# A change to a kernel

A Trainium2 kernel in raw Bass. Each change is traced through the code before it is run; then its result is given, and at the end why.

## The inputs

From the reference program:

~~~python
kernel_name = 'mk_gnn_preln_d4_gnn_r32_d20f0c'
~~~

The reference program's inputs, by name, type and shape:

~~~text
x: float32 [3125, 64]
src: int32 [53125]
dst: int32 [53125]
edge_attr_16: float32 [53125, 16]
edge_attr_64: float32 [53125, 64]
edge_attr_9: float32 [53125, 9]
edge_type_8: int32 [53125]
L0_gnn_W1: float32 [136, 64]
L0_gnn_b1: float32 [64]
L0_gnn_W2: float32 [64, 64]
L0_gnn_b2: float32 [64]
L1_gnn_W: float32 [64, 256]
L1_gnn_W_edge: float32 [16, 256]
L1_gnn_att_src: float32 [4, 64]
L1_gnn_att_dst: float32 [4, 64]
L1_gnn_att_edge: float32 [4, 64]
L1_gnn_bias: float32 [256]
L1_gnn_Wp: float32 [256, 64]
L1_gnn_bp: float32 [64]
L1_gnn_gamma: float32 [64]
L1_gnn_beta: float32 [64]
L2_gnn_W: float32 [64, 64]
L2_gnn_b: float32 [64]
L3_gnn_Wq: float32 [64, 128]
L3_gnn_Cqk: float32 [64, 9, 128]
L3_gnn_Cv: float32 [64, 9, 128]
L3_gnn_k_w1: float32 [64, 64]
L3_gnn_k_b1: float32 [64]
L3_gnn_k_w2: float32 [64, 128]
L3_gnn_k_b2: float32 [128]
L3_gnn_v_w1: float32 [64, 64]
L3_gnn_v_b1: float32 [64]
L3_gnn_v_w2: float32 [64, 128]
L3_gnn_v_b2: float32 [128]
L3_gnn_W_out: float32 [128, 64]
L3_gnn_W_self: float32 [64, 64]
L3_gnn_gamma: float32 [64]
L3_gnn_beta: float32 [64]
~~~

## The kernel

This version passes the check below. Parts that the changes do not touch are left out, as marked.

~~~python
from contextlib import ExitStack
import concourse.bass as bass
from concourse import mybir
F32 = mybir.dt.float32
BF16 = mybir.dt.bfloat16
I32 = mybir.dt.int32
ALU = mybir.AluOpType
ACT = mybir.ActivationFunctionType
AX = mybir.AxisListType
N = 3125
D = 64
E = 53125
PN = 125
NJ = N // PN
W = 128
# ... lines 16 to 21 left out
NW = N + W
REL = 8
EPS = 1e-5
# ... lines 25 to 29 left out
class Chain:
    def __init__(self, eng, sem):
        self.eng, self.sem, self.n = eng, sem, 0
    def mark(self, ins):
        self.n += 1
        ins.then_inc(self.sem, 1)
    def link(self, ins):
        self.mark(ins)
        self.eng.wait_ge(self.sem, self.n)
class LoopChain:
    def __init__(self, eng, sem, i, steps, done=0):
        self.eng, self.sem, self.at, self.k, self.steps = eng, sem, i * steps, done, steps
    def link(self, ins):
        self.mark(ins)
        self.eng.wait_ge(self.sem, self.at + self.k)
    def mark(self, ins):
        self.k += 1
        ins.then_inc(self.sem, 1)
    def done(self):
        assert self.k == self.steps, (self.k, self.steps)
def rounds(n, k):
    return [(a, min(k, n - a)) for a in range(0, n, k)]
def build(nc, A, out):
    with ExitStack() as ctx:
        def sb(name, shape, dt=F32):
            return ctx.enter_context(nc.sbuf_tensor(name, shape, dt))
        layer = ExitStack()
        sems = []
        def tmp(name, shape, dt=F32):
            return layer.enter_context(nc.sbuf_tensor(name, shape, dt))
        def sem(name):
            sems.append(nc.alloc_semaphore(name=name))
            return sems[-1]
# ... lines 63 to 69 left out
        psum = ctx.enter_context(nc.psum_tensor("psum", [128, 8 * 512], F32))
        bank = [psum[:, b * 512:(b + 1) * 512] for b in range(8)]
        X = sb("X", [PN, NJ, D])
        H = sb("H", [PN, NJ, D])
        HT_all = sb("HT", [128, N])
        HT = HT_all[0:D, :]
        acc = sb("acc", [128, 3, NW])
        ident = sb("ident", [128, 128])
# ... lines 78 to 86 left out
        st = sb("st", [PN, 8, NJ])
        cnt = sb("cnt", [PN, NJ])
# ... lines 89 to 109 left out
        node_cols = lambda v: v[:, 0:N].rearrange("c (p j) -> c j p", j=NJ)
        def ln_relu_steps(c, s_var, s_std, n, dst=H, src=X, relu=True, XC=None):
            dve = c.eng
            bc = lambda r: st[:, r, :].unsqueeze(2).to_broadcast([PN, NJ, D])
            c.link(dve.tensor_reduce(st[:, 0, :], src[:], AX.X, ALU.add))
            c.link(dve.tensor_scalar(st[:, 1, :], st[:, 0, :], -1.0 / D, None, ALU.mult))
            c.link(dve.tensor_tensor(XC[:], src[:], bc(1), ALU.add))
            c.link(dve.tensor_tensor(dst[:], XC[:], XC[:], ALU.mult))
            c.link(dve.tensor_reduce(st[:, 2, :], dst[:], AX.X, ALU.add))
            dve.tensor_scalar(st[:, 3, :], st[:, 2, :], 1.0 / D, EPS, ALU.mult, ALU.add).then_inc(s_var, 1)
            dve.wait_ge(s_std, n)
            c.link(dve.reciprocal(st[:, 5, :], st[:, 4, :]))
            c.link(dve.tensor_tensor(dst[:], XC[:], bc(5), ALU.mult))
            if relu:
                c.link(dve.tensor_scalar(dst[:], dst[:], 0.0, None, ALU.max))
        def ln_part(c, J, n, s_var, s_std, src, XC, sq, dst):
            dve = c.eng
            width = J.stop - J.start
            bc = lambda r: st[:, r, J].unsqueeze(2).to_broadcast([PN, width, D])
# ... lines 129 to 140 left out
        def ln_std_step(act, s_var, s_std, n):
            act.wait_ge(s_var, n)
            act.activation(st[:, 4, :], st[:, 3, :], ACT.Sqrt).then_inc(s_std, 1)
        def transpose_steps(pe, s_t, s_free, src=H):
            for r, (j0, n) in enumerate(rounds(NJ, 4)):
                if r >= 2:
                    pe.wait_ge(s_free, r - 1)
                for j in range(n):
                    last = pe.transpose(bank[r % 2][0:D, j * PN:(j + 1) * PN], src[:, j0 + j, :], ident[0:PN, 0:PN])
                last.then_inc(s_t, 1)
        def transposed_copy_steps(act, s_t, s_free, dst=HT):
# ... lines 152 to 209 left out
        ER = 4
# ... lines 211 to 216 left out
        one = tmp("one0", [128, UT, 128])
# ... lines 218 to 227 left out
        XC = one[0:PN, 0:NJ, 0:D]
        R0 = rounds(NJ, 4)
        NB = 6
        HALVES = [(slice(0, 12), 3), (slice(12, NJ), len(R0))]
# ... lines 232 to 237 left out
            def _(pool):
                pool.memset(w2x[:], 0.0).then_inc(c_pool, 1)
                pool.memset(wre[:], 0.0).then_inc(c_pool, 1)
                pool.memset(ident[:], 0.0).then_inc(c_pool, 1)
                pool.iota(iota_i[:], [[1, 128]], 0, 0).then_inc(c_pool, 1)
                pool.iota(iota_pi[:], [[0, 1]], 0, 1).then_inc(c_pool, 1)
                pool.wait_ge(c_pool, 5)
                pool.affine_select(out=ident[:], in_=ident[:], compare_op=ALU.not_equal, fill=1.0, base=0,
                                   pattern=[[-1, 128]], channel_multiplier=1).then_inc(c_pool, 1)
                pool.affine_select(out=w2x[:, D:D + 6], in_=w2x[:, D:D + 6], compare_op=ALU.not_equal, fill=1.0,
                                   base=-D, pattern=[[-1, 6]], channel_multiplier=1).then_inc(c_zero, 1)
                pool.memset(re[:], 0.0).then_inc(e0_ones, 1)
                pool.memset(msg[:, :, :, D:D + 1], 1.0).then_inc(e0_ones, 1)
                pool.wait_ge(l_i, 48)
                pool.wait_ge(n0_oa, len(PARTS) * 16)
                gather_program(ga, pool, TA, D, e0_g, e0_pre)
# ... lines 254 to 445 left out
            def _(pe):
                for r, (j0, n) in enumerate(rounds(NJ, 4)):
                    if r >= 2:
                        pe.wait_ge(m0_f, r - 1)
                    for j in range(n):
                        last = pe.matmul(bank[r % 2][0:PN, j * 128:j * 128 + MS], node_cols(acc[0:MS, 0])[:, j0 + j, :],
                                         w2x[:], start=True, stop=True)
                    last.then_inc(m0_m, 1)
            @block.vector
            def _(dve):
                c = Chain(dve, m0_dve)
                c.link(dve.tensor_tensor(X[:], X[:], H[:], ALU.add))
                for r, (j0, n) in enumerate(rounds(NJ, 4)):
                    dve.wait_ge(m0_m, r + 1)
                    P = bank[r % 2][0:PN, 0:n * 128].rearrange("p (j f) -> p j f", j=n)
                    c.mark(dve.tensor_tensor(X[:, j0:j0 + n, :], X[:, j0:j0 + n, :], P[:, :, 0:D], ALU.add))
                    c.mark(dve.tensor_copy(cnt[:, j0:j0 + n], P[:, :, D]))
                    c.mark(dve.tensor_copy(loop_a[:, j0:j0 + n, :], P[:, :, D + 1:D + 5]))
                    c.mark(dve.tensor_scalar(selfs[:, j0:j0 + n], P[:, :, D + 5], 1.0, None, ALU.max))
                    dve.wait_ge(m0_dve, c.n)
                    dve.sem_inc(m0_f, 1)
# ... lines 467 to 494 left out
            sems_of["bank"] = psum_bank
# ... lines 496 to 510 left out
            c.link(dve.tensor_tensor_scan(f1[0:R, :], pen[0:R, 0:128], S["bank"][0:R, 0:128], -BIG, ALU.add, ALU.max))
# ... lines 512 to 515 left out
            c.link(dve.tensor_copy(crow[:, 0:heads, 1:SG + 1], S["bank"][0:1, 256:256 + R].rearrange("p (h t) -> p h t", h=heads)))
# ... lines 517 to 523 left out
            c.link(dve.tensor_copy(ccol[0:R, :], S["bank"][0:R, 384:385]))
            c.link(dve.tensor_tensor_scan(f1[0:R, :], pen[0:R, 0:128], S["bank"][0:R, 0:128], ccol[0:R, 0:1], ALU.add, ALU.max))
# ... lines 526 to 536 left out
        def softmax_pe_0(pe, S, q, heads, scores=am):
# ... lines 538 to 587 left out
        def bf16_operands(act, S, i, k, Dw, ob, one, s_one, s_done):
# ... lines 589 to 595 left out
            act.activation(ob[:, k % 2, :], one[:, k * GT:(k + 1) * GT, :].rearrange("p t n -> p (t n)"), ACT.Copy).then_inc(s_done, 1)
# ... lines 597 to 604 left out
        with nc.Block() as block:
            @block.sync
            def _(sp):
                sp.wait_ge(k_d, 1)
                sp.dma_start(lastr[:, 1:NT + 1], A["dst"][W - 1:W, :]).then_inc(k_l, 16)
# ... lines 610 to 652 left out
            def _(dve):
                c = Chain(dve, k_d)
                c.mark(dve.memset(lastr[:, 0:1], -2))
                c.mark(dve.memset(pen[:], 0.0))
                c.mark(dve.memset(prow[:], -BIG))
                c.mark(dve.tensor_copy(dst_f[:], dst_i[:]))
                dve.wait_ge(k_l, 16)
                c.mark(dve.tensor_tensor(pl[:], lastr[:, 1:NT + 1], lastr[:, 0:NT], ALU.is_equal))
                c.link(dve.tensor_tensor(ql[:], base_i[0:1, :], lastr[:, 0:NT], ALU.is_equal))
                c.mark(dve.tensor_scalar(pl[:], pl[:], -1.0, BIG, ALU.add, ALU.mult))
                c.mark(dve.tensor_scalar(ql[:], ql[:], -1.0, BIG, ALU.add, ALU.mult))
        WD = 4 * 64
        wsd = sb("wsd", [D, 2, 4])
        wst = sb("wst", [128, 2, D])
        biasc = sb("biasc", [128, 2])
        biasb = sb("biasb", [128, 2, PN])
        cb = sb("cb", [PN, D])
        bpb = sb("bpb", [PN, D])
        gamma = sb("gamma", [PN, D])
        beta = sb("beta", [PN, D])
# ... lines 673 to 690 left out
        XC = tmp("n1_XC", [PN, NJ, D])
        with nc.Block() as block:
            @block.gpsimd
            def _(pool):
                pool.memset(zb[:], 0.0).then_inc(n1_z, 1)
                pool.memset(wT[:], 0.0).then_inc(n1_w, 1)
                pool.memset(acc[:, 0:2, :], 0.0).then_inc(n1_sums, 1)
                pool.wait_ge(n1_dve, 8)
                pool.tensor_copy(trow[:, :, 0:D], H[:]).then_inc(n1_row, 1)
            @block.sync
            def _(sp):
                sp.dma_start(gw[:], A["L1_gnn_W"]).then_inc(n1_l, 16)
                sp.dma_start(att[:, 0], A["L1_gnn_att_src"].rearrange("h c -> (h c)").unsqueeze(0).partition_broadcast(D)).then_inc(n1_l, 16)
                sp.dma_start(att[:, 1], A["L1_gnn_att_dst"].rearrange("h c -> (h c)").unsqueeze(0).partition_broadcast(D)).then_inc(n1_l, 16)
                sp.dma_start(wp[:], A["L1_gnn_Wp"].rearrange("(g p) o -> p g o", g=2)).then_inc(n1_l, 16)
                sp.dma_start(bpb[:], A["L1_gnn_bp"].partition_broadcast(PN)).then_inc(n1_l, 16)
                sp.dma_start(gamma[:], A["L1_gnn_gamma"].partition_broadcast(PN)).then_inc(n1_l, 16)
                sp.dma_start(beta[:], A["L1_gnn_beta"].partition_broadcast(PN)).then_inc(n1_l, 16)
# ... lines 709 to 711 left out
                sp.dma_start(T1W[N:NW, :], zb[:]).then_inc(n1_o, 16)
# ... lines 713 to 716 left out
                sp.dma_start(T1W[0:N, :].rearrange("(p j) f -> p j f", p=PN), dwb[:]).then_inc(n1_o, 16)
# ... lines 718 to 756 left out
            def _(act):
                act.activation(shared[:], selfs[:], ACT.Ln).then_inc(n1_ln, 1)
                ln_std_step(act, n1_var, n1_std, 1)
                transposed_copy_steps(act, n1_t, n1_tc)
            @block.tensor
            def _(pe):
                pe.wait_ge(n1_l, 8 * 16)
                for g in range(2):
                    last = pe.transpose(bank[4][:, g * D:(g + 1) * D], gw[:, g * 128:(g + 1) * 128], ident[0:D, 0:D])
                last.then_inc(n1_pw, 1)
                pe.wait_ge(n1_dve, 8)
                transpose_steps(pe, n1_t, n1_tc)
                pe.wait_ge(n1_dve, 12)
                pe.wait_ge(n1_tc, len(rounds(NJ, 4)))
                for j in range(NJ):
                    last = pe.matmul(bank[6][0:PN, j * 8:(j + 1) * 8], HT[:, j * PN:(j + 1) * PN],
                                     wsd[:].rearrange("k a h -> k (a h)"), start=True, stop=True)
                last.then_inc(n1_m, 1)
                pe.wait_ge(n1_dve, 16)
                for g in range(2):
                    pe.matmul(bank[5][:, g * D:(g + 1) * D], wT[:, g, :], wp[:, g, :], start=True, stop=True)
                for g in range(2):
                    last = pe.matmul(bank[7][0:PN, 0:D], biasb[:, g, :], wp[:, g, :], start=(g == 0), stop=(g == 1))
                last.then_inc(n1_pw, 1)
# ... lines 781 to 802 left out
        HALF = CT // 2
# ... lines 804 to 806 left out
        one = HT_all[:, 0:OR * GT * 128].rearrange("p (t n) -> p t n", n=128)
# ... lines 808 to 814 left out
        same = tmp("same", [128, 129])
# ... lines 816 to 849 left out
        with nc.Block() as block:
            @block.gpsimd
            def _(pool):
                for g in range(G):
                    if g >= RG:
                        pool.wait_ge(e1_spec, g - RG + 1)
                    for t in range(GT):
                        pool.indirect_dma_start(ga[:, ring(g) + t, :], None, T1, bass.IndirectOffsetOnAxis(
                            ap=src_i[:, g * GT + t:g * GT + t + 1], axis=0)).then_inc(e1_g[g % RG], 16)
            @block.sync
            def _(sp):
# ... lines 861 to 867 left out
                sp.dma_start(last_i[:, 1:NT + 1], A["dst"][W - 1:W, :].partition_broadcast(128)).then_inc(e1_rows, 16)
# ... lines 869 to 881 left out
            def _(act):
# ... lines 883 to 900 left out
                def exponents(c):
                    act.wait_ge(e1_x, c + 1)
                    act.activation(wt, wt, ACT.Exp).then_inc(e1_e, 1)
                    act.activation(tiny[:, 2:3], tiny[:, 1:2], ACT.Exp).then_inc(e1_f0, 1)
                def back_on_edges(c):
# ... lines 906 to 908 left out
                    act.activation(ex1[:, c % 2, :], lt[:, 0:128], ACT.Copy).then_inc(e1_ex, 1)
# ... lines 910 to 922 left out
            def _(pe):
                def logits(g):
                    pe.wait_ge(e1_oT, g + 1)
                    pe.wait_ge(e1_w[g % UG], (g // UG + 1) * 64)
                    half, tiles = divmod(g * GT, HALF)
                    if tiles == 0 and half >= 2:
                        pe.wait_ge(e1_half, half - 1)
# ... lines 930 to 954 left out
                def logits_in_rows(c):
# ... lines 956 to 959 left out
                    pe.transpose(lt[:, 128:256], lg[:, 1, :], ident[:]).then_inc(e1_T, 1)
# ... lines 961 to 970 left out
                def weights_on_edges(c):
                    pe.wait_ge(e1_ab, c + 1)
                    pe.transpose(lt[:, 0:128], ab, ident[:]).then_inc(e1_B, 1)
# ... lines 974 to 999 left out
            def _(dve):
# ... lines 1001 to 1013 left out
                def link(ins):
                    k.mark(ins)
                    if len(todo) > 1:
                        add_next()
                    dve.wait_ge(e1_c, k.n)
# ... lines 1019 to 1045 left out
                def half_logits(half):
                    dve.wait_ge(e1_P, (half + 1) * (HALF // GT))
# ... lines 1048 to 1148 left out
                def hold(c):
# ... lines 1150 to 1152 left out
                    link(dve.tensor_tensor(ratio[:], held[:].unsqueeze(1).to_broadcast([4, 2, D]),
                                             rodd[:].unsqueeze(2).to_broadcast([4, 2, D]), ALU.mult))
                    dve.sem_inc(e1_fix, 1)
                def settle(c, start):
                    dve.wait_ge(e1_own, c)
                    dve.wait_ge(e1_acc, acc_n[0])
                    a = acc[:, 0:2, bass.ds(start, 1)]
                    k.link(dve.tensor_tensor(a, a, rb[:, 66:68].unsqueeze(2), ALU.add))
                def weigh(g):
                    c, t0 = g // CG, g % CG * GT
                    dve.wait_ge(e1_ex, c + 1)
                    if g % CG == 0:
                        if c >= 2:
                            dve.wait_ge(e1_spec, (c - 1) * CG)
                        dve.tensor_tensor(hrow(exs[:, c % 2, :]), hrow(ex1[:, c % 2, :]),
                                          spec[:, c * CT:(c + 1) * CT].unsqueeze(1).to_broadcast([128, 4, CT]), ALU.mult).then_inc(e1_exs, 1)
# ... lines 1169 to 1172 left out
                    for t in range(0, GT, n):
                        y = ga[:, ring(g) + t:ring(g) + t + n, 0:D].unsqueeze(2).to_broadcast([128, n, 4, D])
                        last = dve.tensor_tensor(wy[:, g % YR, t:t + n], y, w[:, t:t + n, :].unsqueeze(3).to_broadcast([128, n, 4, D]),
# ... lines 1176 to 1180 left out
                for x in range(G + SPEC + 1):
                    c = x // CG - 1
                    soft = 0 <= c < NC
                    if 0 <= x - SPEC < G:
                        todo.extend((x - SPEC, t, b) for t, b in enumerate(starts))
# ... lines 1186 to 1203 left out
                        carried_ratios(c)
                    if 0 <= x - WEIGH < G:
                        weigh(x - WEIGH)
                    if x % CG == 7 and soft and c:
                        hold(c)
                    while todo:
                        add_next()
                    if 0 <= x + 1 - SPEC < G:
# ... lines 1212 to 1271 stand in the diff
        dis = sb("dis", [PN, NJ])
        F = 128
        w1kv = sb("w1kv", [128, F])
        b1kv = sb("b1kv", [F, 1])
        w2kv = sb("w2kv", [F, 2 * F])
# ... lines 1277 to 1335 stand in the diff
        e2_o = [sem(f"e2_o{k}") for k in range(ER)]
        e2_pad, e2_one, e2_S, e2_acc, e2_H, e2_h, e2_W, e2_v, e2_sp = [sem("e2_" + x) for x in
            ("pad", "one", "S", "acc", "H", "h", "W", "v", "sp")]
        ga = tmp("ga2", [128, UT, D])
        one = tmp("one2", [128, UT, 128])
        ef = tmp("ef", [128, ER, GT * W])
        hid = tmp("hid", [F, 2, GT * W])
        wkvo = tmp("wkvo", [128, ER, GT * 2 * F])
        kvp = lambda k: psum[:, (4 + k % 2 * 2) * 512:(6 + k % 2 * 2) * 512]
# ... lines 1345 to 1350 stand in the diff
                def body(i, k):
                    g = i * UG + k
# ... lines 1353 to 1358 stand in the diff
                    sp.wait_ge(e2_o[slot], NI * UG // ER * 16)
            @block.tensor
            def _(pe):
                def networks(i, k):
                    g = i * UG + k
                    pe.wait_ge(e2_h, g + 1)
                    wait(pe, e2_v, g - 1)
                    for t in range(GT):
                        last = pe.matmul(kvp(k)[:, t * 256:(t + 1) * 256], hid[:, k % 2, t * 128:(t + 1) * 128], w2kv[:],
                                         start=True, stop=True)
                    last.then_inc(e2_W, 1)
                def body(i, k):
# ... lines 1371 to 1373 left out
                    pe.matmul(bank[2 + k % 2][:], w1kv[:], ef[:, k % ER, :], start=True, stop=True).then_inc(e2_H, 1)
                    if before(i, k):
                        networks(*before(i, k))
                    pe.wait_ge(e2_one, g + 1)
                    pe.wait_ge(e2_g[k], i * 64 + 64)
                    wait(pe, e2_acc, (g - 1) * GT)
                    for t in range(GT):
                        pair = k * GT + t // 2 * 2
# ... lines 1382 to 1387 stand in the diff
            @block.scalar
            def _(act):
                def body(i, k):
                    g = i * UG + k
                    act.wait_ge(e2_H, g + 1)
                    wait(act, e2_W, g - 1)
                    act.activation(hid[:, k % 2, :], bank[2 + k % 2][:], ACT.Relu, bias=b1kv[:, 0:1]).then_inc(e2_h, 1)
                    if back(i, k, 2):
                        store(*back(i, k, 2))
                def store(i, k):
                    g = i * UG + k
# ... lines 1399 to 1404 stand in the diff
            @block.vector
            def _(dve):
                def with_bias(i, k):
                    g = i * UG + k
                    dve.wait_ge(e2_W, g + 1)
                    if back(i, k, ER):
                        dve.wait_ge(e2_o[k % ER], i * (UG // ER * 16) + (k // ER) * 16)
                    dve.tensor_tensor(wkvo[:, k % ER, :].rearrange("p (t f) -> p t f", t=GT),
                                      kvp(k).rearrange("p (t f) -> p t f", t=GT),
                                      b2kv[:].unsqueeze(1).to_broadcast([128, GT, 2 * F]), ALU.add).then_inc(e2_v, 1)
                def add_sums(i, k):
# ... lines 1416 to 1418 left out
                    for t, b in enumerate(starts):
                        wait(dve, e2_acc, g * GT + t)
                        half = slice(t % 2 * D, t % 2 * D + D)
                        a = acc[half, 0, bass.ds(b, W)]
                        dve.tensor_tensor(a, a, bank[k % 2][half, t * 128:(t + 1) * 128], ALU.add).then_inc(e2_acc, 1)
                def body(i, k):
                    g = i * UG + k
                    wait(dve, e2_S, g - 7)
                    one_hot_ring_step(one, dve, i, k, e2_one)
# ... lines 1428 to 1434 stand in the diff
        layer.close()
        m2_m, m2_f, m2_dve, m2_x, m2_q = [sem("m2_" + x) for x in ("m", "f", "dve", "x", "q")]
        NZ = 5
        wq = sb("wq", [D, F])
        ckv = sb("ckv", [128, NZ, 2 * F])
        w_out = sb("w_out", [F, D])
        w_self = sb("w_self", [D, D])
# ... lines 1442 to 1444 left out
        XX = dram("XX", [N, 2 * D])
        QW = dram("QW", [N, F])
        n3_l, n3_p, n3_dve, n3_var, n3_std, n3_t, n3_tc, n3_q, n3_qc, n3_ox, n3_oq, n3_h, n3_x = [sem("n3_" + x) for x in
            ("l", "p", "dve", "var", "std", "t", "tc", "q", "qc", "ox", "oq", "h", "x")]
        NL3 = 9
        R3 = rounds(NJ, 4)
        HALVES = [(slice(0, 12), 3), (slice(12, NJ), len(R3))]
        PARTS = [(0, 3), (3, 5), (5, 7)]
        J_of = lambda part: slice(R3[part[0]][0], sum(R3[part[1] - 1]))
# ... lines 1454 to 1460 left out
        (e3_one, e3_oa, e3_X, e3_z, e3_wq, e3_V, e3_ev, e3_s, e3_S, e3_acc, e3_M, e3_Mx, e3_i, e3_pad) = [
            sem("e3_" + x) for x in
            ("one", "oa", "X", "z", "wq", "V", "ev", "s", "S", "acc", "M", "Mx", "i", "pad")]
# ... lines 1464 to 1468 left out
        ga = tmp("ga3", [128, GR * GT, F])
        one = tmp("one3", [128, OR * GT, 128])
        wkv = tmp("wkv", [128, 2, GT, 2 * F])
        shb = tmp("shb", [128, 2, NZ, GT * W])
        z = tmp("z", [128, 2, NZ, GT * W])
        vw = tmp("vw", [128, UT, F])
        tab = vw[0:PN, 0:NJ, :]
        nodes = z[0:PN].rearrange("p a z e -> p (a z e)")
        XC = nodes[:, 0:NJ * D].rearrange("p (j f) -> p j f", j=NJ)
        yn = nodes[:, NJ * D:2 * NJ * D].rearrange("p (j f) -> p j f", j=NJ)
# ... lines 1479 to 1484 left out
        M3 = spare[:, 0:2 * GT * F].rearrange("p (a t f) -> p a t f", a=2, t=GT)
        kt = spare[:, 2 * GT * F:3 * GT * F]
        qg = acc[:, 2, 0:QR * GT * F].rearrange("p (t f) -> p t f", f=F)
        fac_cols = bank[7][:, 416:448]
        kv_of = lambda k: psum[:, (2 + k % 2 * 2) * 512:(4 + k % 2 * 2) * 512].rearrange("p (t f) -> p t f", t=GT)
        sums_of = lambda half: bank[1] if half else bank[6]
# ... lines 1491 to 1500 left out
        with nc.Block() as block:
            @block.gpsimd
            def _(pool):
# ... lines 1504 to 1521 left out
                pool.wait_ge(n3_ox, len(HALVES) * 16)
# ... lines 1523 to 1535 left out
            def _(sp):
                def weights_load(i, k):
                    g = i * UG + k
                    wait(sp, e3_ev, (g - 1) * 2)
                    sp.dma_start(wkv[:, k % 2].rearrange("p t f -> p (t f)"),
                                 WKV[:, bass.ds(g * GT * 2 * F, GT * 2 * F)]).then_inc(e3_n[k % 2], 16)
                def harmonics_load(i, k):
# ... lines 1543 to 1545 left out
                    sp.dma_start(shb[0:D, k % 2], A["ea9"][0:NS:2, cols].partition_broadcast(D)).then_inc(e3_e[k % 2], 16)
                    sp.dma_start(shb[D:128, k % 2, 0:NZ - 1], A["ea9"][1:NS:2, cols].partition_broadcast(D)).then_inc(e3_e[k % 2], 16)
# ... lines 1548 to 1552 left out
                L = lambda o, i: sp.dma_start(o, i).then_inc(n3_l, 16)
# ... lines 1554 to 1566 left out
                for h, (J, _) in enumerate(HALVES):
                    sp.wait_ge(n3_x, h + 1)
                    sp.dma_start(XX.rearrange("(p j) f -> p j f", p=PN)[:, J, :], twice[:, J].rearrange("p j a f -> p j (a f)")).then_inc(n3_ox, 16)
# ... lines 1570 to 1575 left out
            def _(act):
                def query_rows(r):
                    j0, n = R3[r]
                    act.wait_ge(n3_q, r + 1)
                    act.activation(tab[:, j0:j0 + n, :], bank[2 + r % 2][0:PN, 0:n * 128].rearrange("p (j f) -> p j f", j=n),
                                   ACT.Copy).then_inc(n3_qc, 1)
# ... lines 1582 to 1591 left out
                def weights(i, k):
# ... lines 1593 to 1596 left out
                    act.activation(ob[:, k % 2, :], one[:, k % OR * GT:(k % OR + 1) * GT, :].rearrange("p t n -> p (t n)"),
                                   ACT.Copy).then_inc(e3_Mx, 1)
                    act.wait_ge(S3["xb"], i * 2 + (s + 1))
                    for part in range(3):
                        act.activation(D3[:, k % 2, :, part * 8:(part + 1) * 8],
                                       exb[:, s, part, :].rearrange("p (x t) -> p t x", x=8)[:, kk * GT:(kk + 1) * GT, :],
                                       ACT.Copy).then_inc(e3_Mx, 1)
# ... lines 1604 to 1616 left out
                for r, (j0, n) in enumerate(R3):
                    J = slice(j0, j0 + n)
                    act.wait_ge(m2_x, r + 1)
                    act.activation(yn[:, J, :], XC[:, J, :], ACT.Square).then_inc(m2_q, 1)
                ln_std_step(act, n3_var, n3_std, 1)
                for h, (J, _) in enumerate(HALVES):
                    act.wait_ge(n3_h, h + 1)
                    act.activation(twice[:, J, 1, :], twice[:, J, 0, :], ACT.Copy).then_inc(n3_x, 1)
                for r, (j0, n) in enumerate(R3):
                    act.wait_ge(n3_t, r + 1)
                    act.activation(HT[0:D, j0 * PN:(j0 + n) * PN], bank[r % 2][0:D, 0:n * PN], ACT.Copy).then_inc(n3_tc, 1)
# ... lines 1628 to 1633 left out
            def _(pe):
# ... lines 1635 to 1691 left out
                def node_transposes(r):
                    j0, n = R3[r]
                    pe.wait_ge(n3_h, 1 if r < HALVES[0][1] else 2)
# ... lines 1695 to 1726 left out
            def _(dve):
                c = Chain(dve, n3_dve)
                def square_sums(r):
                    j0, n = R3[r]
                    dve.wait_ge(m2_q, r + 1)
                    c.link(dve.tensor_reduce(st[:, 2, j0:j0 + n], yn[:, j0:j0 + n, :], AX.X, ALU.add))
                for r, (j0, n) in enumerate(R3):
                    J = slice(j0, j0 + n)
                    bc = lambda v: v.unsqueeze(2).to_broadcast([PN, n, D])
# ... lines 1736 to 1743 left out
                    dve.tensor_tensor(XC[:, J, :], X[:, J, :], bc(st[:, 1, J]), ALU.add).then_inc(m2_x, 1)
# ... lines 1745 to 1748 left out
                dve.tensor_scalar(st[:, 3, :], st[:, 2, :], 1.0 / D, EPS, ALU.mult, ALU.add).then_inc(n3_var, 1)
# ... lines 1750 to 1757 left out
                dve.memset(acc[:, 0:2, :], 0.0).then_inc(e3_zero, 1)
# ... lines 1759 to 1770 left out
                def keys_and_values(i, k):
# ... lines 1772 to 1776 left out
                    dve.tensor_tensor(q, q, wkv[:, k % 2, :, 0:F], ALU.mult).then_inc(e3_wq, 1)
# ... lines 1778 to 1781 left out
                    dve.tensor_tensor(three(kt), kv_of(k)[:, :, 0:F], q, ALU.mult).then_inc(e3_ev, 1)
# ... lines 1783 to 1785 left out
                    dve.tensor_reduce(am3[:, s].rearrange("p (h t) -> p t h", h=8)[:, kk * GT:(kk + 1) * GT, :],
                                      kt.rearrange("p (t h c) -> p t h c", t=GT, h=8), AX.X, ALU.add).then_inc(e3_s, 1)
                def values(i, k):
# ... lines 1789 to 1793 left out
                    dve.tensor_tensor(M3[:, k % 2].rearrange("p t (h c) -> p t h c", h=8),
                                      vw[:, k * GT:(k + 1) * GT, :].rearrange("p t (h c) -> p t h c", h=8),
                                      w.unsqueeze(3).to_broadcast([128, GT, 8, 16]), ALU.mult).then_inc(e3_M, 1)
                def add_sums(i, k, half, starts):
# ... lines 1798 to 1800 left out
                    for t in range(2 * half, 2 * half + 2):
# ... lines 1802 to 1806 left out
                        if t == 2 * half:
                            dve.wait_ge(e3_S, SPARE + g * 2 + (half + 1))
# ... lines 1809 to 1811 left out
                def exponents(c, q, s):
                    m = softmax_dve_4(dve, S3, c, q, 8)
                    dve.tensor_tensor(ex[:, s, 0, :], am3[:, s], m, ALU.subtract).then_inc(S3["less"], 1)
                    dve.wait_ge(S3["less"], q + 1)
                    dve.sem_inc(S3["sub"], 1)
# ... lines 1817 to 1867 left out
        with nc.Block() as block:
# ... lines 1869 to 1894 left out
            def _(pe):
# ... lines 1896 to 1903 left out
                for n, (a, w) in enumerate(CH):
# ... lines 1905 to 1911 left out
                    pe.matmul(o, w_out[:], node_cols(acc[:, 0])[:, a:a + w, :], start=False, stop=True).then_inc(m3_m, 1)
# ... lines 1913 to 1921 left out
            def _(act):
                for n, (a, w) in enumerate(CH):
                    act.wait_ge(m3_m, n + 1)
                    act.activation(OT[:, a * PN:(a + w) * PN], bank[2 + n % 2][0:D, 0:w * PN], ACT.Copy,
                                   accum_out=osum[:, n:n + 1]).then_inc(m3_c, 1)
                act.wait_ge(m3_dve, 2)
                act.activation(sq[:], OT[:], ACT.Square, bias=bn[:, 1:2], accum_out=bn[:, 2:3]).then_inc(m3_q, 1)
                act.wait_ge(m3_dve, 4)
                act.activation(bn[:, 4:5], bn[:, 3:4], ACT.Sqrt).then_inc(m3_sd, 1)
            @block.sync
            def _(sp):
                for part in (1, 2):
                    sp.dma_start(sel_b[8 * part:8 * part + 8, :], sel_b[0:8, :]).then_inc(m3_s, 16)
                o = out.rearrange("(p j) f -> p j f", p=PN)
                for r, (j0, n) in enumerate(rounds(NJ, 4)):
                    sp.wait_ge(m3_x, r + 1)
                    sp.dma_start(o[:, j0:j0 + n, :], X[:, j0:j0 + n, :]).then_inc(m3_o, 16)
                sp.wait_ge(m3_o, 16 * len(rounds(NJ, 4)))
        end_of_layer()
def kernel(**inputs):
# ... lines 1942 to 1951 left out
    dst = a["dst"].T.reshape(-1)
# ... lines 1953 to 1965 left out
~~~

## The check

Each version is built for the chip and then run in the instruction-level simulator with its race detector on. The run must end, and the outputs must be finite and agree with the reference within bounds. A version can fail by a data race, a semaphore race, a deadlock, NaN or inf, wrong values, a read of memory that it has not written, or a refusal by the build. The simulator fills memory that was never written with NaN and refuses most reads of bytes that still belong to an earlier tile. The race detector takes semaphore waits and drains, with what follows from them, as order. Queue order serves between TensorE's matmuls and transposes, except in the row-tile case below; on another engine it does not order a compute instruction's write after an earlier compute instruction's read, whatever the distance. It also counts as data races, when nothing orders them, two engines on one PSUM bank and 32-partition quadrant, reads included; two matmuls from different row tiles of one tiling mode into one bank and quadrant; and two Pool instructions in which different Q7 cores both read or both write the same 16 partitions, the cores being counted from each operand's start partition. A wait on an engine's compute instruction covers its earlier compute instructions. Most reads of SBUF or PSUM bytes last written under another tensor's name are refused, padding included.

## Change 1, to the kernel above

~~~diff
--- before.py
+++ after.py
@@ -1212,60 +1212,6 @@
                         starts = bases_of(dve, (x + 1 - SPEC) // UG, (x + 1 - SPEC) % UG)
                     if x % CG == 0 and 1 <= c - 1 < NC:
                         first = bases_of(dve, (c - 1) * CG // UG, (c - 1) * CG % UG)[0]
-        layer.close()
-        m1_t, m1_dve, m1_act, m1_x = [sem("m1_" + x) for x in ("t", "dve", "act", "x")]
-        m1_var, m1_std = sem("m1_var"), sem("m1_std")
-        XC = tmp("m1_XC", [PN, NJ, D])
-        yn = tmp("m1_yn", [PN, NJ, D])
-        low = tmp("m1_low", [PN, NJ, D])
-        R1 = rounds(NJ, 8)
-        with nc.Block() as block:
-            @block.tensor
-            def _(pe):
-                for j0, n in R1:
-                    for j in range(j0, j0 + n):
-                        for a in range(2):
-                            last = pe.matmul(psum[0:PN, j * D:(j + 1) * D], node_cols(acc[:, a])[:, j, :], wst[:, a, :],
-                                             start=a == 0, stop=a == 1)
-                    last.then_inc(m1_t, 1)
-            @block.gpsimd
-            def _(pool):
-                pool.tensor_tensor(X[:], X[:], beta[:].unsqueeze(1).to_broadcast([PN, NJ, D]), ALU.add).then_inc(m1_x, 1)
-            @block.vector
-            def _(dve):
-                c = Chain(dve, m1_dve)
-                def projected(r):
-                    j0, n = R1[r]
-                    J = slice(j0, j0 + n)
-                    dve.wait_ge(m1_t, r + 1)
-                    c.link(dve.tensor_tensor(XC[:, J, :], psum[0:PN, j0 * D:(j0 + n) * D].rearrange("p (j f) -> p j f", j=n),
-                                             cb[:].unsqueeze(1).to_broadcast([PN, n, D]), ALU.add))
-                    c.link(dve.tensor_scalar(low[:, J, :], XC[:, J, :], 0.0, None, ALU.min))
-                    c.mark(dve.scalar_tensor_tensor(H[:, J, :], XC[:, J, :], 0.0, H[:, J, :], ALU.max, ALU.add))
-                def with_elu(r):
-                    j0, n = R1[r]
-                    J = slice(j0, j0 + n)
-                    dve.wait_ge(m1_act, r + 1)
-                    dve.wait_ge(m1_dve, c.n)
-                    c.mark(dve.scalar_tensor_tensor(H[:, J, :], low[:, J, :], -1.0, H[:, J, :], ALU.add, ALU.add))
-                for r in range(len(R1)):
-                    projected(r)
-                    if r:
-                        with_elu(r - 1)
-                with_elu(len(R1) - 1)
-                dve.wait_ge(m1_dve, c.n)
-                bc = lambda v: v[:].unsqueeze(1).to_broadcast([PN, NJ, D])
-                ln_relu_steps(c, m1_var, m1_std, 1, dst=yn, src=H, relu=False, XC=XC)
-                c.link(dve.tensor_tensor(yn[:], yn[:], bc(gamma), ALU.mult))
-                dve.wait_ge(m1_x, 1)
-                c.link(dve.tensor_tensor(X[:], X[:], yn[:], ALU.add))
-            @block.scalar
-            def _(act):
-                for r, (j0, n) in enumerate(R1):
-                    J = slice(j0, j0 + n)
-                    act.wait_ge(m1_dve, 2 if r == 0 else 4 * r + 1)
-                    act.activation(low[:, J, :], low[:, J, :], ACT.Exp).then_inc(m1_act, 1)
-                ln_std_step(act, m1_var, m1_std, 1)
         end_of_layer()
         w2t = sb("w2t", [128, D])
         b2b = sb("b2b", [PN, D])
@@ -1277,59 +1223,17 @@
         b2kv = sb("b2kv", [128, 2 * F])
         T2 = dram("T2", [N, D])
         WKV = dram("WKV", [W, NT * 2 * F])
-        n2_l, n2_z, n2_dve, n2_var, n2_std, n2_deg, n2_t, n2_tc, n2_o = [sem("n2_" + x) for x in
-            ("l", "z", "dve", "var", "std", "deg", "t", "tc", "o")]
-        XC = tmp("n2_XC", [PN, NJ, D])
-        yn = tmp("n2_yn", [PN, NJ, D])
-        with nc.Block() as block:
-            @block.gpsimd
-            def _(pool):
-                pool.memset(w2kv[:], 0.0).then_inc(n2_z, 1)
-            @block.vector
-            def _(dve):
-                dve.memset(w1kv[D:128, :], 0.0).then_inc(n2_z, 1)
-                c = Chain(dve, n2_dve)
-                c.link(dve.tensor_scalar(st[:, 6, :], cnt[:], 1.0, None, ALU.add))
-                dve.wait_ge(n2_deg, 1)
-                c.link(dve.reciprocal(dis[:], st[:, 7, :]))
-                ln_relu_steps(c, n2_var, n2_std, 1, XC=XC)
-                c.mark(dve.tensor_tensor(yn[:], H[:], dis[:].unsqueeze(2).to_broadcast([PN, NJ, D]), ALU.mult))
-                c.mark(dve.memset(acc[D:128, 0, :], 0.0))
-                c.mark(dve.memset(acc[0:D, 0, N:NW], 0.0))
-            @block.scalar
-            def _(act):
-                act.wait_ge(n2_dve, 1)
-                act.activation(st[:, 7, :], st[:, 6, :], ACT.Sqrt).then_inc(n2_deg, 1)
-                ln_std_step(act, n2_var, n2_std, 1)
-                for r, (j0, n) in enumerate(rounds(NJ, 4)):
-                    act.wait_ge(n2_t, r + 1)
-                    act.activation(node_cols(acc[0:D, 0])[:, j0:j0 + n, :], bank[r % 2][0:D, 0:n * PN].rearrange("c (j p) -> c j p", j=n),
-                                   ACT.Copy).then_inc(n2_tc, 1)
-            @block.tensor
-            def _(pe):
-                pe.wait_ge(n2_dve, 11)
-                transpose_steps(pe, n2_t, n2_tc, src=yn)
-            @block.sync
-            def _(sp):
-                for half in range(2):
-                    sp.dma_start(w2t[half * D:half * D + D, :], A["L2_gnn_WT"]).then_inc(n2_l, 16)
-                sp.dma_start(b2b[:], A["L2_gnn_b"].partition_broadcast(PN)).then_inc(n2_l, 16)
-                L = lambda o, i: sp.dma_start(o, i).then_inc(n2_l, 16)
-                L(w1kv[0:D, 0:D], A["L3_gnn_v_w1"])
-                L(w1kv[0:D, D:F], A["L3_gnn_k_w1"])
-                sp.wait_ge(n2_z, 2)
-                L(w2kv[D:F, 0:F], A["L3_gnn_k_w2"])
-                L(w2kv[0:D, F:2 * F], A["L3_gnn_v_w2"])
-                L(b2kv[:, 0:F], A["L3_gnn_k_b2"].partition_broadcast(128))
-                L(b2kv[:, F:2 * F], A["L3_gnn_v_b2"].partition_broadcast(128))
-                with nc.allow_non_contiguous_dma(reason="biases as columns"):
-                    L(b1kv[0:D, :], A["L3_gnn_v_b1"].rearrange("a f -> f a"))
-                    L(b1kv[D:F, :], A["L3_gnn_k_b1"].rearrange("a f -> f a"))
-                sp.wait_ge(n2_dve, 11)
-                sp.dma_start(T2.rearrange("(p j) f -> p j f", p=PN), yn[:]).then_inc(n2_o, 16)
-                sp.wait_ge(n2_o, 16)
-                sp.wait_ge(n2_l, 11 * 16)
-        layer.close()
+        m1_t, m1_dve, m1_l, m1_act, m1_x, m1_c, m1_q, m1_g, m1_var, m1_std = [sem("m1_" + x) for x in
+            ("t", "dve", "l", "act", "x", "c", "q", "g", "var", "std")]
+        n2_l, n2_z, n2_deg, n2_dve, n2_c, n2_q, n2_var, n2_std, n2_h, n2_t, n2_tc, n2_o = [sem("n2_" + x) for x in
+            ("l", "z", "deg", "dve", "c", "q", "var", "std", "h", "t", "tc", "o")]
+        XC = tmp("m1_XC", [PN, NJ, D])
+        XG = tmp("m1_XG", [PN, NJ, D])
+        yn = tmp("m1_yn", [PN, NJ, D])
+        low = tmp("m1_low", [PN, NJ, D])
+        R1 = rounds(NJ, 8)
+        R2 = rounds(NJ, 4)
+        HALVES = [(slice(0, 12), 3), (slice(12, NJ), len(R2))]
         e2_g = [sem(f"e2_g{k}") for k in range(UG)]
         ER = 4
         e2_e = [sem(f"e2_e{k}") for k in range(ER)]
@@ -1345,6 +1249,20 @@
         with nc.Block() as block:
             @block.gpsimd
             def _(pool):
+                pool.memset(w2kv[:], 0.0).then_inc(n2_z, 1)
+                pool.wait_ge(n2_z, 1)
+                pool.memset(w1kv[D:128, :], 0.0).then_inc(n2_z, 1)
+                pool.memset(ef[D:128, :, :], 0.0).then_inc(e2_pad, 1)
+                pool.wait_ge(n2_z, 2)
+                pool.wait_ge(e2_pad, 1)
+                pool.tensor_tensor(X[:], X[:], beta[:].unsqueeze(1).to_broadcast([PN, NJ, D]), ALU.add).then_inc(m1_x, 1)
+                for r, (j0, n) in enumerate(R1):
+                    J = slice(j0, j0 + n)
+                    pool.wait_ge(m1_c, r + 1)
+                    pool.tensor_tensor(XG[:, J, :], XC[:, J, :], gamma[:].unsqueeze(1).to_broadcast([PN, n, D]), ALU.mult).then_inc(m1_g, 1)
+                pool.wait_ge(m1_x, 1)
+                pool.wait_ge(m1_g, len(R1))
+                pool.wait_ge(n2_o, 2 * 16)
                 gather_program(ga, pool, T2, D, e2_g, e2_S)
             @block.sync
             def _(sp):
@@ -1353,6 +1271,23 @@
                     wait(sp, e2_H, g - ER + 1)
                     sp.sem_inc(e2_sp, 1)
                     sp.dma_start(ef[0:D, k % ER, :], A["ea64"][:, bass.ds(g * GT * W, GT * W)]).then_inc(e2_e[k % ER], 16)
+                for half in range(2):
+                    sp.dma_start(w2t[half * D:half * D + D, :], A["L2_gnn_WT"]).then_inc(n2_l, 16)
+                sp.dma_start(b2b[:], A["L2_gnn_b"].partition_broadcast(PN)).then_inc(n2_l, 16)
+                L = lambda o, i: sp.dma_start(o, i).then_inc(n2_l, 16)
+                sp.wait_ge(n2_z, 2)
+                L(w1kv[0:D, 0:D], A["L3_gnn_v_w1"])
+                L(w1kv[0:D, D:F], A["L3_gnn_k_w1"])
+                L(w2kv[D:F, 0:F], A["L3_gnn_k_w2"])
+                L(w2kv[0:D, F:2 * F], A["L3_gnn_v_w2"])
+                L(b2kv[:, 0:F], A["L3_gnn_k_b2"].partition_broadcast(128))
+                L(b2kv[:, F:2 * F], A["L3_gnn_v_b2"].partition_broadcast(128))
+                with nc.allow_non_contiguous_dma(reason="biases as columns"):
+                    L(b1kv[0:D, :], A["L3_gnn_v_b1"].rearrange("a f -> f a"))
+                    L(b1kv[D:F, :], A["L3_gnn_k_b1"].rearrange("a f -> f a"))
+                for h, (J, _) in enumerate(HALVES):
+                    sp.wait_ge(n2_h, h + 1)
+                    sp.dma_start(T2.rearrange("(p j) f -> p j f", p=PN)[:, J, :], yn[:, J, :]).then_inc(n2_o, 16)
                 sp.wait_ge(e2_pad, 1)
                 each_group(sp, body)
                 for slot in range(ER):
@@ -1382,6 +1317,21 @@
                         last = pe.matmul(bank[k % 2][:, t * 128:(t + 1) * 128], ga[:, pair:pair + 2, :].rearrange("p a f -> p (a f)"),
                                          one[:, k * GT + t, :], start=True, stop=True)
                     last.then_inc(e2_S, 1)
+                for j0, n in R1:
+                    for j in range(j0, j0 + n):
+                        for a in range(2):
+                            last = pe.matmul(psum[0:PN, j * D:(j + 1) * D], node_cols(acc[:, a])[:, j, :], wst[:, a, :],
+                                             start=a == 0, stop=a == 1)
+                    last.then_inc(m1_t, 1)
+                for r, (j0, n) in enumerate(R2):
+                    pe.wait_ge(n2_h, 1 if r < HALVES[0][1] else 2)
+                    if r >= 2:
+                        pe.wait_ge(n2_tc, r - 1)
+                    for j in range(n):
+                        last = pe.transpose(bank[r % 2][0:D, j * PN:(j + 1) * PN], yn[:, j0 + j, :], ident[0:PN, 0:PN])
+                    last.then_inc(n2_t, 1)
+                pe.wait_ge(n2_tc, len(R2))
+                pe.wait_ge(n2_l, 11 * 16)
                 pe.wait_ge(e2_pad, 1)
                 each_group(pe, body)
                 networks(NI - 1, UG - 1)
@@ -1399,6 +1349,34 @@
                     act.wait_ge(e2_v, g + 1)
                     act.sem_inc(e2_sp, 1)
                     act.dma_start(WKV[:, bass.ds(g * GT * 2 * F, GT * 2 * F)], wkvo[:, k % ER, :]).then_inc(e2_o[k % ER], 16)
+                def exponents(r):
+                    j0, n = R1[r]
+                    act.wait_ge(m1_l, r + 1)
+                    act.activation(low[:, j0:j0 + n, :], low[:, j0:j0 + n, :], ACT.Exp).then_inc(m1_act, 1)
+                def squares(r):
+                    j0, n = R1[r]
+                    act.wait_ge(m1_c, r + 1)
+                    act.activation(yn[:, j0:j0 + n, :], XC[:, j0:j0 + n, :], ACT.Square).then_inc(m1_q, 1)
+                for r in range(len(R1)):
+                    exponents(r)
+                    if 0 < r < len(R1) - 1:
+                        squares(r - 1)
+                act.wait_ge(n2_dve, 1)
+                act.activation(st[:, 7, :], st[:, 6, :], ACT.Sqrt).then_inc(n2_deg, 1)
+                squares(len(R1) - 2)
+                squares(len(R1) - 1)
+                ln_std_step(act, m1_var, m1_std, 1)
+                for h, (J, _) in enumerate(HALVES):
+                    act.wait_ge(n2_c, h + 1)
+                    act.activation(H[:, J, :], XC[:, J, :], ACT.Square).then_inc(n2_q, 1)
+                for h, (J, _) in enumerate(HALVES):
+                    act.wait_ge(n2_var, h + 1)
+                    act.activation(st[:, 4, J], st[:, 3, J], ACT.Sqrt).then_inc(n2_std, 1)
+                for r, (j0, n) in enumerate(R2):
+                    act.wait_ge(n2_t, r + 1)
+                    act.activation(node_cols(acc[0:D, 0])[:, j0:j0 + n, :], bank[r % 2][0:D, 0:n * PN].rearrange("c (j p) -> c j p", j=n),
+                                   ACT.Copy).then_inc(n2_tc, 1)
+                act.wait_ge(n2_l, 11 * 16)
                 each_group(act, body)
                 store(NI - 1, UG - 2)
                 store(NI - 1, UG - 1)
@@ -1428,7 +1406,65 @@
                     if before(i, k):
                         add_sums(*before(i, k))
                         with_bias(*before(i, k))
-                dve.memset(ef[D:128, :, :], 0.0).then_inc(e2_pad, 1)
+                c = Chain(dve, m1_dve)
+                c2 = Chain(dve, n2_dve)
+                c2.mark(dve.tensor_scalar(st[:, 6, :], cnt[:], 1.0, None, ALU.add))
+                def projected(r):
+                    j0, n = R1[r]
+                    J = slice(j0, j0 + n)
+                    dve.wait_ge(m1_t, r + 1)
+                    c.link(dve.tensor_tensor(XC[:, J, :], psum[0:PN, j0 * D:(j0 + n) * D].rearrange("p (j f) -> p j f", j=n),
+                                             cb[:].unsqueeze(1).to_broadcast([PN, n, D]), ALU.add))
+                    dve.tensor_scalar(low[:, J, :], XC[:, J, :], 0.0, None, ALU.min).then_inc(m1_l, 1)
+                    c.link(dve.scalar_tensor_tensor(H[:, J, :], XC[:, J, :], 0.0, H[:, J, :], ALU.max, ALU.add))
+                def with_elu(r):
+                    j0, n = R1[r]
+                    J = slice(j0, j0 + n)
+                    dve.wait_ge(m1_act, r + 1)
+                    c.link(dve.scalar_tensor_tensor(H[:, J, :], low[:, J, :], -1.0, H[:, J, :], ALU.add, ALU.add))
+                    c.link(dve.tensor_reduce(st[:, 0, J], H[:, J, :], AX.X, ALU.add))
+                    c.link(dve.tensor_scalar(st[:, 1, J], st[:, 0, J], -1.0 / D, None, ALU.mult))
+                    dve.tensor_tensor(XC[:, J, :], H[:, J, :], st[:, 1, J].unsqueeze(2).to_broadcast([PN, n, D]), ALU.add).then_inc(m1_c, 1)
+                def square_sums(r):
+                    j0, n = R1[r]
+                    dve.wait_ge(m1_q, r + 1)
+                    c.link(dve.tensor_reduce(st[:, 2, j0:j0 + n], yn[:, j0:j0 + n, :], AX.X, ALU.add))
+                for r in range(len(R1)):
+                    projected(r)
+                    if r:
+                        with_elu(r - 1)
+                    if r > 1:
+                        square_sums(r - 2)
+                with_elu(len(R1) - 1)
+                square_sums(len(R1) - 2)
+                square_sums(len(R1) - 1)
+                dve.tensor_scalar(st[:, 3, :], st[:, 2, :], 1.0 / D, EPS, ALU.mult, ALU.add).then_inc(m1_var, 1)
+                dve.wait_ge(n2_deg, 1)
+                c.link(dve.reciprocal(dis[:], st[:, 7, :]))
+                dve.wait_ge(m1_std, 1)
+                c.link(dve.reciprocal(st[:, 5, :], st[:, 4, :]))
+                dve.wait_ge(m1_g, len(R1))
+                dve.wait_ge(m1_x, 1)
+                wide = lambda k, J: st[:, k, J].unsqueeze(2).to_broadcast([PN, J.stop - J.start, D])
+                for J, _ in HALVES:
+                    c.link(dve.tensor_tensor(yn[:, J, :], XG[:, J, :], wide(5, J), ALU.mult))
+                    c.link(dve.tensor_tensor(X[:, J, :], X[:, J, :], yn[:, J, :], ALU.add))
+                    c.link(dve.tensor_reduce(st[:, 0, J], X[:, J, :], AX.X, ALU.add))
+                    c.link(dve.tensor_scalar(st[:, 1, J], st[:, 0, J], -1.0 / D, None, ALU.mult))
+                    dve.tensor_tensor(XC[:, J, :], X[:, J, :], wide(1, J), ALU.add).then_inc(n2_c, 1)
+                for h, (J, _) in enumerate(HALVES):
+                    dve.wait_ge(n2_q, h + 1)
+                    c.link(dve.tensor_reduce(st[:, 2, J], H[:, J, :], AX.X, ALU.add))
+                    dve.tensor_scalar(st[:, 3, J], st[:, 2, J], 1.0 / D, EPS, ALU.mult, ALU.add).then_inc(n2_var, 1)
+                for h, (J, _) in enumerate(HALVES):
+                    dve.wait_ge(n2_std, h + 1)
+                    c.link(dve.reciprocal(st[:, 5, J], st[:, 4, J]))
+                    c.link(dve.tensor_tensor(st[:, 5, J], st[:, 5, J], dis[:, J], ALU.mult))
+                    dve.scalar_tensor_tensor(yn[:, J, :], XC[:, J, :], 0.0, wide(5, J), ALU.max, ALU.mult).then_inc(n2_h, 1)
+                c.mark(dve.memset(acc[D:128, 0, :], 0.0))
+                c.link(dve.memset(acc[0:D, 0, N:NW], 0.0))
+                dve.wait_ge(n2_tc, len(R2))
+                dve.wait_ge(n2_l, 11 * 16)
                 each_group(dve, body)
                 add_sums(NI - 1, UG - 1)
                 with_bias(NI - 1, UG - 1)
~~~

### Trace

1. Hunks in order.
- Hunk 1 removes a `layer.close()` and the m1 block (matmuls into psum, ELU, LayerNorm, X update). `end_of_layer()` stays.
- Hunk 2 removes the n2 block and its `layer.close()`. It declares 10 m1 and 12 n2 semaphores, tmps XC, XG, yn, low, and R1, R2, HALVES.
- Pool: zeroes w2kv, w1kv[64:128], ef[64:128], then X+beta, XG, and waits before the gathers.
- SP: 11 weight loads on n2_l and two T2 stores on n2_o.
- PE: m1 matmuls on banks 0-3, transposes on banks 0/1, waits.
- ACT: Exp, Square, Sqrt, copies into acc.
- DVE: both LayerNorms, memsets of acc, waits.

2. Tmps and lifetime. Is e1's scratch freed now that `layer.close()` is gone? The body of `end_of_layer` is left out. The old code placed `sb("w2t")` and `tmp("n2_XC")` directly after it with the m1 tmps open before it. That fits a helper that closes the layer, and no printed line contradicts it. New scratch is 4 × 25·64·4 = 25600 bytes. Each of the four is first written inside the block: XC and low by DVE, XG by Pool, yn by ACT `squares`. e3's printed scratch (z and shb at 20480 bytes each, vw, wkv, one3, ga3) is of comparable or larger size, so the growth raises no visible limit.

3. PE matmuls. R1 = (0,8),(8,8),(16,8),(24,1). Columns j*64: round 0 fills 0-511 (bank 0), round 1 bank 1, round 2 bank 2, round 3 starts at 1536 (bank 3). `start=a == 0, stop=a == 1` finishes each group before the next opens. DVE waits `m1_t, r + 1` and reads bank r while PE writes bank r+1, so no bank is shared.

4. ACT/DVE handshake, by hand.
- DVE: projected(0) gives m1_l 1; projected(1) gives m1_l 2; with_elu(0) waits m1_act 1 and gives m1_c 1.
- ACT: exp0, exp1, sq0 (m1_c 1), exp2 (m1_l 3).
- DVE: projected(2) gives m1_l 3 with no wait on ACT; with_elu(1) needs m1_act 2 and gives m1_c 2; square_sums(0) needs m1_q 1, which sq0 supplies.
- projected(3) gives m1_l 4. with_elu(2) needs m1_act 3, given by exp2 after sq0. square_sums(1) needs m1_q 2: sq1 follows exp2 and needs m1_c 2, present. with_elu(3) needs m1_act 4: exp3 follows sq1.
- ACT then waits `n2_dve, 1`, met by DVE's first instruction, then runs sq2 and sq3. square_sums(2) and (3) get m1_q 3 and 4.
The circle never closes on itself.

5. Is there a write after read on XC? with_elu overwrites XC[J], read earlier by the min and by the max-add. The max-add is linked, and its wait also covers the min. Pool and ACT read XC after m1_c. DVE's next write to XC sits after `dve.wait_ge(m1_g, len(R1))`, and all four m1_q have been waited through square_sums. low is rewritten by ACT only after m1_l, and DVE reads it back after m1_act. The Trainium skill says a same-engine read after write on VectorE needs a semaphore: H, st 0, st 1 and st 2 each pass through `c.link`.

6. First LayerNorm tail. st3 carries m1_var 1; ACT writes st4 and raises m1_std; DVE waits and writes st5, linked. `dis` waits n2_deg. yn is overwritten only after its four linked square sums. XG holds gamma·XC, so XG·rstd equals the old (XC·rstd)·gamma up to rounding. X has beta, guarded by `dve.wait_ge(m1_x, 1)`.

7. Second LayerNorm. HALVES are columns 0-11 and 12-24. DVE issues n2_c 1 and 2 before waiting on n2_q. ACT writes the squares into H[J] after n2_c; that increment covers DVE's earlier reads of H. DVE rewrites st3[J] after m1_std, so the earlier ACT read is done. ACT rewrites st4[J] after n2_var, behind the linked reciprocal that read st4. Both n2_var increments come before DVE waits `n2_std`. The st1 columns differ between halves, so the unlinked XC subtraction of half one does not meet half two's st1 write. relu(XC)·(rstd·dis) equals relu(XC·rstd)·dis because rstd is positive. H now ends as squares instead of the normalised rows; the printed later lines do not read H, and the m2 lines that might are left out.

8. yn consumers. DVE writes yn[J] after X's linked read of yn. SP and PE wait n2_h 1, then 2; R2 rounds 0-2 cover columns 0-11 and rounds 3-6 cover 12-24, matching `HALVES[0][1]` = 3. Banks 0/1 were last read by projected(0) and (1), earlier on DVE than n2_h. Round 2 waits n2_tc 1, round 6 waits n2_tc 5. Four transposes take 500 of 512 columns.

9. acc. ACT writes acc[0:64,0,0:3125] after n2_t, behind all m1 matmuls on PE. DVE zeroes acc[64:128,0,:] and the 128-column tail after m1_t 4, so PE's reads are finished, and the areas are disjoint from ACT's. The final `c.link` plus `dve.wait_ge(n2_tc, len(R2))` order add_sums behind everything.

10. Weights. Loads on n2_l: 2 + 1 + 2 + 2 + 2 + 2 = 11, so 176 is the full total. No partial value is waited on, so the skill's warning about in-flight DMAs sharing a semaphore does not bite. SP waits n2_z 2 before any load into the zeroed buffers. PE, ACT and DVE each wait 176 before their loops, covering w1kv, w2kv, b1kv, b2kv and, with the block's end, w2t and b2b.

11. Pool. Do different Q7 cores write the same partitions? w2kv starts at 0 and w1kv at 64, with `pool.wait_ge(n2_z, 1)` between. w1kv and ef both start at 64, so the same cores serve them. X starts at 0 after waits n2_z 2 and e2_pad 1. XG shares X's start. All operands are in SBUF, legal for Pool. The gathers wait n2_o 32, the sum of both T2 stores, so T2 is whole. SP issues those stores before waiting on anything the gathers drive.

12. Loop entry. PE waits n2_tc 7 before writing banks 0/1 again. Banks 2/3 were read by DVE before n2_h, which PE observed. e2_pad reaches 1 from Pool; SP and PE wait for it before ef is loaded or multiplied. No added line increments e2_S, e2_H, e2_v or e2_acc, so the loop counts start at zero as the formulas assume.

13. Weighing. No fault follows from the printed lines. The riskiest new access is ACT's Square into H and the reuse of yn as scratch; `act.wait_ge(n2_c, h + 1)` and the linked square sums close it. What remains is the unseen body of `end_of_layer` and unseen later reads of H. The forecast is a pass.

Verdict before the run: it passes the check (chance of passing: 86 in 100).

### Result

The version passed the check.

## Why change 1 passed

A near version failed with a data race:

~~~text
RaceCondition: Serialization hazard (Pool instruction with Q7 core 0 writing SBUF partitions 64-79 then Pool instruction with Q7 core 4 writing SBUF partitions 64-79): the earlier instruction is Pool instruction #867 and engine Pool is only synchronized with Pool instructions through #866 when the current instruction issues; two Q7 cores both reading, or both writing, the same 16 SBUF partitions at the same time can corrupt data and hang the Pool engine (seen on trn2 hardware). Make the Pool engine wait for the earlier instruction's completion before it issues the current one.
Earlier instruction:
[cut]
~~~

From that version to this one:

~~~diff
--- before.py
+++ after.py
@@ -1250,7 +1250,10 @@
             @block.gpsimd
             def _(pool):
+                pool.memset(w2kv[:], 0.0).then_inc(n2_z, 1)
+                pool.wait_ge(n2_z, 1)
+                pool.memset(w1kv[D:128, :], 0.0).then_inc(n2_z, 1)
                 pool.memset(ef[D:128, :, :], 0.0).then_inc(e2_pad, 1)
-                pool.memset(w2kv[:], 0.0).then_inc(n2_z, 1)
-                pool.memset(w1kv[D:128, :], 0.0).then_inc(n2_z, 1)
+                pool.wait_ge(n2_z, 2)
+                pool.wait_ge(e2_pad, 1)
                 pool.tensor_tensor(X[:], X[:], beta[:].unsqueeze(1).to_broadcast([PN, NJ, D]), ALU.add).then_inc(m1_x, 1)
                 for r, (j0, n) in enumerate(R1):
@@ -1258,4 +1261,6 @@
                     pool.wait_ge(m1_c, r + 1)
                     pool.tensor_tensor(XG[:, J, :], XC[:, J, :], gamma[:].unsqueeze(1).to_broadcast([PN, n, D]), ALU.mult).then_inc(m1_g, 1)
+                pool.wait_ge(m1_x, 1)
+                pool.wait_ge(m1_g, len(R1))
                 pool.wait_ge(n2_o, 2 * 16)
                 gather_program(ga, pool, T2, D, e2_g, e2_S)
~~~

The place most easily broken is the start of the Pool queue. A Pool compute instruction counts its Q7 cores from the operand's start partition. In `w2kv[:]`, start 0, core 4 writes partitions 64-79. In `w1kv[D:128, :]` and `ef[D:128, :, :]`, start 64, core 0 writes them. The message gives the rule: two cores writing the same 16 partitions need a wait on the earlier instruction. The Trainium skill's GPSIMD page adds that consecutive Pool instructions are no barrier between cores.

The near version issued the `ef` memset, then the `w2kv` memset with nothing between: core 0, then core 4. That is likely the reported pair; the message names no tensors. Its `w1kv` memset, followed at once by the `X` add from partition 0, has the same core order. Its `w2kv` then `w1kv` had the opposite order.

Here `w2kv` goes first and `pool.wait_ge(n2_z, 1)` separates it from `w1kv`. `w1kv` and `ef` share start 64, hence the same cores. `pool.wait_ge(n2_z, 2)` and `pool.wait_ge(e2_pad, 1)` finish both before the `X` add. The `XG` multiplies start at 0 like the `X` add.

On a chip. No chip run of this version is shown, and a pass in the simulator leaves that open.

The trace in hindsight. The forecast was right. Step 11 decided it: it asked whether different Q7 cores write the same partitions and closed each change of start with its wait, the spot where the near version failed. Recounting gives 25600 bytes of new scratch, 11 loads for 176, 7 transpose rounds and an m1 handshake that completes.

Step 13 named the Square into `H` as the riskiest access, whereas the near run shows the Pool memset order to be where a close version broke. Step 2 rested on the left-out body of `end_of_layer`, and step 7 on left-out later lines for reads of `H`. The pass settles both for the check.

To carry over. When Pool memsets are added or moved into one block, list each operand's start partition in queue order, and wherever the start changes over shared partitions, look for a wait on the earlier instruction's completion.
